# Cross-attention, routed experts, selective scan and a second expert layer

A Trainium2 kernel in raw Bass, and a series of changes to it. Each change is traced through the code, then its result is given.

The kernel runs attention over the sequences and then interleaves two jobs: a routed expert layer worked in slot tiles, and a selective scan worked in units. For each unit, Pool forms the products in `S`, ACT writes decays to PSUM `DA`, DVE scans and multiplies by `Cb`, and PE sums the states. For each tile, PE uses `TURN`, `UP` and `DOWN` (banks of `PS`), ACT applies tanh and copies results out, and DVE gates the hidden values. A combine phase then adds the expert outputs, normalises and forms second-layer logits, after which a second expert pair runs on split float32r operands. Every engine runs its own stream, and counting semaphores such as `up_ready`, `hh_ready` and `hc_ready` order them.

## The inputs

The reference program's inputs, by name, type and shape:

~~~text
x: float32 [4, 512, 512]
ctx_1024: float32 [4, 512, 256]
L0_xattn_Wq: float32 [128, 256]
L0_xattn_bq: float32 [128]
L0_xattn_Wk: float32 [128, 256]
L0_xattn_bk: float32 [128]
L0_ffn_router_w: float32 [512, 16]
L0_ffn_gate_w: float32 [16, 512, 192]
L0_ffn_up_w: float32 [16, 512, 192]
L0_ffn_down_w: float32 [16, 192, 512]
L1_xattn_in_proj_w: float32 [512, 256]
L1_xattn_conv_w: float32 [512, 1, 4]
L1_xattn_conv_b: float32 [512]
L1_xattn_x_proj_w: float32 [48, 512]
L1_xattn_dt_proj_w: float32 [512, 16]
L1_xattn_dt_proj_b: float32 [512]
L1_xattn_A_log: float32 [512, 16]
L1_xattn_D: float32 [512]
L1_ffn_gate_w: float32 [8, 512]
L1_ffn_w1: float32 [8, 512, 2048]
L1_ffn_b1: float32 [8, 2048]
L1_ffn_w2: float32 [8, 2048, 512]
L1_ffn_b2: float32 [8, 512]
~~~

## The kernel

This version passes the check below. Parts that the changes do not touch are left out, as marked.

~~~python
from contextlib import ExitStack, contextmanager
import concourse.bass as bass
from concourse import mybir
ALU = mybir.AluOpType
ACT = mybir.ActivationFunctionType
AX = mybir.AxisListType.X
F32 = mybir.dt.float32
F32R = mybir.dt.float32r
I32 = mybir.dt.int32
U32 = mybir.dt.uint32
ds = bass.ds
P = 128
EPS = 1e-5
TOP = 2
DMA = 16
PAIR = 2
WQ = 4
class Steps:
    def __init__(self, eng, sem):
        self.eng, self.sem, self.n, self.base = eng, sem, 0, 0
    def mark(self, ins):
        ins.then_inc(self.sem, 1)
        self.n += 1
    def wait(self, apart=None):
        if apart:
            apart(self.eng, self.sem, self.base + self.n)
        else:
            self.eng.wait_ge(self.sem, self.base + self.n)
    @contextmanager
    def loop(self, trips, per):
        before = self.n
        with self.eng.Fori(0, trips) as i:
            self.base = i * per
            yield i
        assert self.n - before == per, f"{self.n - before} steps in the body, not {per}"
        self.base, self.n = 0, before + trips * per
def build_program(nc, x, ctx, Wq, bq, Wk, bk, router_w, gate_w, up_w, down_w, in_w, conv_w, conv_b,
                  xp_w, dtp_w, dtp_b, A_log, D_skip, gate2_w, w1, b1, w2, b2, out):
    B, L, DM = x.shape
    C = ctx.shape[2]
    CK = C // P
    T = L // P
    NT = B * T
    K = DM // P
    E, _, F = gate_w.shape
    FH = F // 2
    NS = A_log.shape[1]
    DI = in_w.shape[0]
    DC = DI // P
    R = dtp_w.shape[1]
    TAPS = conv_w.shape[2]
    XD = R + 2 * NS
    E2, _, FF = w1.shape
    FT = FF // P
    SLOT_TILES = B * L * TOP // P + E
    SLOTS = SLOT_TILES * P
    NP = NS // PAIR
    UB = DC * NP
    HP = NP // 2
    GB = 2 * DC
    assert UB == 2 * NS and UB == GB * HP
    def place(u):
        return u // (UB // 2), u // HP % DC, u // (UB // 2) * HP + u % HP
    assert DI == DM == L and SLOT_TILES == (B - 1) * NS and F == 2 * FH and TAPS == 4 and E == NS
    def dram(name, shape):
        return nc.dram_tensor(name, shape, F32, kind="Internal").ap()
# ... lines 67 to 74 left out
    with top:
        def sem(name):
            return top.enter_context(nc.semaphore(name))
        def sb(stack, name, shape, dt=F32):
            return stack.enter_context(nc.sbuf_tensor(name, shape, dt))
        DA = [top.enter_context(nc.psum_tensor(f"decay{i}", [P, PAIR, L], F32)) for i in range(2)]
        PS = [DA[i // 2][:, i % 2, :] for i in range(4)]
        PS += [top.enter_context(nc.psum_tensor(f"bank{i}", [P, 512], F32))[:] for i in range(4, 8)]
        YS, TURN, UP, DOWN = PS[4:8]
# ... lines 84 to 101 left out
        DT = sb(a, "DT", [P, B, DC, L])
        DTU = sb(a, "DTU", [P, B, DC, L])
        U = sb(a, "U", [P, DC, L])
# ... lines 105 to 111 left out
        SC = sb(a, "SC", [P, NT, E])
# ... lines 113 to 118 left out
        XP = sb(s, "XP", [P, DC, L + TAPS - 1])
        XH = sb(s, "XH", [P, DC, L])
        ZZ = sb(s, "ZZ", [P, DC, L])
        ND = sb(s, "ND", [P, DC, L])
        RL = sb(s, "RL", [P, DC, L])
# ... lines 124 to 139 left out
        QKT = sb(q, "QKT", [P, 2, L])
        XNT = sb(q, "XNT", [P, K, L])
        ATT = sb(q, "ATT", [P, K, L])
        PR = sb(q, "PR", [P, T, L])
        X1A = sb(q, "X1A", [P, T, DM])
        XN1 = sb(q, "XN1", [P, T, DM])
        XN = sb(q, "XN", [P, T, DM])
        XB = sb(q, "XB", [P, T, DM])
# ... lines 148 to 154 left out
        S = [sb(m, f"S{j}", [P, PAIR, L]) for j in range(NP)]
# ... lines 156 to 161 left out
        IF = sb(r, "IF", [P, TOP, NT])
        OH = sb(r, "OH", [P, TOP, NT, E])
        MM = sb(r, "MM", [P, NT, E])
        PX = sb(r, "PX", [P, NT + 1, E])
        PO = sb(r, "PO", [P, NT, E])
        PSEL = sb(r, "PSEL", [P, TOP, NT, E])
# ... lines 168 to 185 left out
        tile_hot = sb(r, "tile_hot", [P, TOP, NT, SLOT_TILES])
        cmpj = tile_hot[:, 0].rearrange("p t j -> p (t j)").rearrange("p (j e) -> p j e", e=E)
        r.close()
        f = ExitStack()
        WGU = [sb(f, f"WGU{i}", [P, 2, K, F]) for i in range(2)]
        WD = [sb(f, f"WD{i}", [FH, 2, DM]) for i in range(2)]
        XG = [sb(f, f"XG{i}", [P, DM]) for i in range(2)]
        XGT = [sb(f, f"XGT{i}", [P, K, P]) for i in range(2)]
        gcol = [sb(f, f"gcol{i}", [P, 1], I32) for i in range(2)]
        TG = [sb(f, f"TG{i}", [P, F]) for i in range(2)]
        HH = [sb(f, f"HH{i}", [P, F]) for i in range(2)]
        HT = [sb(f, f"HT{i}", [FH, 2, P]) for i in range(2)]
        YT = sb(f, "YT", [P, DM])
        f.close()
        m.close()
        g = ExitStack()
        X1 = sb(g, "X1", [P, T, DM])
        X2 = [sb(g, f"X2_{i}", [P, T, DM]) for i in range(2)]
        X3 = sb(g, "X3", [P, T, DM])
        Y1 = sb(g, "Y1", [P, T, DM])
        Y2 = sb(g, "Y2", [P, T, DM])
        ZT = sb(g, "ZT", [P, T, DM])
# ... lines 208 to 231 left out
        HF = [sb(h, f"HF{i}", [P, L]) for i in range(2)]
        HFH = [sb(h, f"HFH{i}", [P, L], F32R) for i in range(2)]
        HFL = [sb(h, f"HFL{i}", [P, L], F32R) for i in range(2)]
        O = sb(h, "O", [P, T, DM])
# ... lines 236 to 238 left out
        XS = sb(h, "XS", [P, K // 2, L])
        XSH = [sb(h, f"XSH{i}", [P, K, L], F32R) for i in range(2)]
        XSL = [sb(h, f"XSL{i}", [P, K, L], F32R) for i in range(2)]
# ... lines 242 to 322 left out
        part_ready = sem("part_ready")
        x2_ready = sem("x2_ready")
        var2_ready = sem("var2_ready")
        rstd2_ready = sem("rstd2_ready")
        var3_ready = sem("var3_ready")
        rstd3_ready = sem("rstd3_ready")
        pow_done = sem("pow_done")
        zt_ready = sem("zt_ready")
        gated = sem("gated")
        gt_ready = sem("gt_ready")
        x3_ready = sem("x3_ready")
        x3_stored = sem("x3_stored")
        xn3_ready = sem("xn3_ready")
        t3_ready = sem("t3_ready")
        t3_copied = sem("t3_copied")
        xt3_stored = sem("xt3_stored")
        lg_ready = sem("lg_ready")
        lg_copied = sem("lg_copied")
        tsum_ready = sem("tsum_ready")
# ... lines 342 to 371 left out
        def wait_apart(eng, sem_, value):
            if not isinstance(value, int):
                reg = wait_regs.setdefault(eng.engine, None) or eng.alloc_register(f"wait_value_{len(wait_regs)}")
                wait_regs[eng.engine] = reg
                eng.reg_mov(reg, value)
                eng.wait_ge(const_ready, 2)
                value = reg
            eng.wait_ge(sem_, value)
        def bank(i, parts, cols):
            return PS[i][0:parts, 0:cols]
# ... lines 382 to 391 left out
        NAT_LOADS, SMALL_LOADS = 3, 11
        AHEAD = 6
        ALL = B * UB
        cuts = [AHEAD + (ALL - AHEAD) * j // SLOT_TILES for j in range(SLOT_TILES + 1)]
        def units(j):
            return list(range(HP, AHEAD)) if j < 0 else list(range(cuts[j], cuts[j + 1])) if j < SLOT_TILES else []
        def split(j):
            us = units(j)
            ends = [i + 1 for i, u in enumerate(us) if u % HP == HP - 1 and i + 1 < len(us)]
            at = ends[0] if ends else (len(us) + 1) // 2
            return us[:at], us[at:], bool(ends)
        def bu(u):
            return u // UB, u % UB
        block = top.enter_context(nc.Block())
        @block.sync
        def _(sp):
# ... lines 408 to 423 left out
            def load_x(b):
                sp.dma_start(XB[:], x[ds(b, 1)].rearrange("b (t p) d -> p (b t) d", p=P)).then_inc(xb_loaded, DMA)
# ... lines 426 to 443 left out
            sequence_transfers(B - 1, True)
            def last_use(j):
                return j // HP * (UB // 2) + (DC - 1) * HP + j % HP + 1
            def load_b(b, j):
                if not isinstance(b, int) or b:
                    sp.wait_ge(dbu_ready, b * UB + (last_use(j) - UB))
                sp.dma_start(Bb[j][:], bc_dram[ds(b, 1), j * PAIR:(j + 1) * PAIR, :].to_broadcast([P, PAIR, L])
                             ).then_inc(bb_loaded[j], DMA)
            def load_c(b, j):
                if not isinstance(b, int) or b:
                    sp.wait_ge(hc_ready, b * UB + (last_use(j) - UB))
                sp.dma_start(Cb[j][:], bc_dram[ds(b, 1), NS + j * PAIR:NS + (j + 1) * PAIR, :].to_broadcast([P, PAIR, L])
                             ).then_inc(cb_loaded[j], DMA)
            def load_u(b, c):
                if not isinstance(b, int) or b:
                    sp.wait_ge(s_summed, b * UB + ((c + 1) * HP - UB // 2))
                sp.dma_start(U[:, c, :], u_dram[ds(b, 1), :, c * L:(c + 1) * L].rearrange("b p f -> (b p) f")
                             ).then_inc(ul_loaded[c], DMA)
            def load_expert(j0, n):
                j = j0 + n
                e = sp.value_load(tile_exp[0:1, ds(j, 1)], min_val=0, max_val=E - 1)
                sp.wait_ge(up_ready, j + 1)
                w = WGU[n % 2]
                sp.dma_start(w[:, 0], gate_w[ds(e, 1)].rearrange("e (p k) f -> (e p) k f", p=P)).then_inc(gu_loaded[n % 2], DMA)
                sp.dma_start(w[:, 1], up_w[ds(e, 1)].rearrange("e (p k) f -> (e p) k f", p=P)).then_inc(gu_loaded[n % 2], DMA)
                sp.wait_ge(down_ready, j + 1)
                sp.dma_start(WD[n % 2][:], down_w[ds(e, 1)].rearrange("e (p k) d -> (e p) k d", p=FH)).then_inc(wd_loaded[n % 2], DMA)
            sp.wait_ge(bc_stored, B * DMA + DMA)
            sp.wait_ge(u_spilled, B * DMA + DMA)
            sp.wait_ge(x1_stored, B * DMA + DMA)
            sp.wait_ge(xn1_stored, B * DMA + DMA)
            sp.wait_ge(dt_ready, B)
            sp.wait_ge(score_copied, B)
            for j in range(NP):
                load_b(0, j)
                load_c(0, j)
                if j < DC:
                    load_u(0, j)
            sp.wait_ge(tex_ready, 1)
            sp.wait_ge(slots_ready, 1)
            def rows_of(j):
                lo, hi = (cuts[j - 1] if j else 0), cuts[j]
                for b in range(1, B):
                    for p in range(NP):
                        if lo < (b - 1) * UB + last_use(p) <= hi:
                            load_b(b, p)
                            load_c(b, p)
                    for c in range(DC):
                        if lo < (b - 1) * UB + UB // 2 + (c + 2) * HP <= hi:
                            load_u(b, c)
            load_expert(0, 0)
            for j in range(SLOT_TILES):
                if j + 1 < SLOT_TILES:
                    load_expert(0, j + 1)
                rows_of(j)
            def load_x1(b):
                sp.dma_start(X1[:], x1_dram[ds(b * T, T)].rearrange("t p d -> p t d")).then_inc(x1_loaded, DMA)
            def load_xs(tb, i):
                if tb + i:
                    sp.wait_ge(xs_split, 2 * tb + i)
                sp.dma_start(XS[:].rearrange("p k l -> p (k l)"), xt_dram[tb, :, i * K // 2 * L:(i + 1) * K // 2 * L]
                             ).then_inc(xs_loaded, DMA)
            def combine_transfers(b):
                if b + 2 < B:
# ... lines 508 to 530 left out
            FQ = FF // WQ
            def load_w1(k, lo, hi, done):
                sp.dma_start(W1R[:, k, :, lo:hi], w1[ds(ev[k], 1), :, lo:hi].rearrange(
                    "e (k p) f -> p (e k) f", p=P)).then_inc(done, DMA)
            def load_w2(k, lo, hi, done):
                sp.dma_start(W2R[:, k, lo // P:hi // P, :], w2[ds(ev[k], 1), lo:hi, :].rearrange(
                    "e (f p) d -> p (e f) d", p=P)).then_inc(done, DMA)
# ... lines 538 to 571 left out
        def _(pool):
# ... lines 573 to 580 left out
            pool.iota(iota_e[:], pattern=[[1, E]], base=0, channel_multiplier=0,
                      allow_small_or_imprecise_dtypes=True).then_inc(const_ready, 1)
            pool.memset(XP[:], 0.0).then_inc(const_ready, 1)
            def rstd_of(count, ready, done):
                pool.wait_ge(ready, count)
                pool.tensor_tensor(rstd[:], vare[:], minus_half[:], ALU.pow).then_inc(done, 1)
# ... lines 587 to 599 left out
            pool.iota(iota_j[:], pattern=[[1, SLOT_TILES]], base=0, channel_multiplier=0,
                      allow_small_or_imprecise_dtypes=True).then_inc(const_ready, 1)
            pool.iota(tokid[:], pattern=[[P, NT]], base=0, channel_multiplier=1,
                      allow_small_or_imprecise_dtypes=True).then_inc(const_ready, 1)
            pool.iota(iota_r[:], pattern=[[1, P]], base=0, channel_multiplier=0,
                      allow_small_or_imprecise_dtypes=True).then_inc(const_ready, 1)
            def dbu(b, u):
                _, c, j = place(u)
                if c == 0:
                    wait_apart(pool, bb_loaded[j], b * DMA + DMA)
                    if not isinstance(b, int):
                        pool.wait_ge(const_ready, 2)
                if not isinstance(b, int) or b or u >= NP:
                    wait_apart(pool, s_summed, b * UB + (u + 1 - NP))
                pool.tensor_tensor(S[u % NP][:], DTU[:, ds(b, 1), c, :].to_broadcast([P, PAIR, L]), Bb[j][:],
                                   ALU.mult).then_inc(dbu_ready, 1)
            def gather(j0, n):
                j = j0 + n
                pool.wait_ge(xgt_ready, j + 1)
                pool.tensor_copy(gcol[n % 2][:], slot_tok[:, ds(j, 1)]).then_inc(gcol_ready, 1)
                wait_apart(pool, gcol_ready, j + 1)
                pool.indirect_dma_start(out=XG[n % 2][:], out_offset=None, in_=xn_dram,
                                        in_offset=bass.IndirectOffsetOnAxis(ap=gcol[n % 2][:, 0:1], axis=0)
                                        ).then_inc(xg_loaded[n % 2], DMA)
            pool.wait_ge(hot_ready, 1)
            for u in range(AHEAD):
                dbu(0, u)
            pool.wait_ge(slots_ready, 1)
            gather(0, 0)
            gather(0, 1)
            for j in range(SLOT_TILES):
                for u in units(j):
                    dbu(*bu(u))
                if j + 2 < SLOT_TILES:
                    gather(0, j + 2)
            def gather_y(b, k, y, count):
                pool.tensor_copy(pcol[k][:], pos[:, k, ds(b * T, T)]).then_inc(pcol_ready, 1)
                wait_apart(pool, pcol_ready, count)
                for t in range(T):
                    pool.indirect_dma_start(
                        out=y[:, t, :], out_offset=None, in_=y_dram,
                        in_offset=bass.IndirectOffsetOnAxis(ap=pcol[k][:, t:t + 1], axis=0)).then_inc(y_loaded[k], DMA)
            def scale_and_shift(n, var, mean, rs, sh, ready, count, done):
                pool.wait_ge(ready, count)
                pool.tensor_tensor(rs[:], var[:], minus_half[:], ALU.pow).then_inc(pow_done, 1)
                pool.wait_ge(pow_done, n)
                pool.tensor_tensor(sh[:], mean[:], rs[:], ALU.mult).then_inc(done, 1)
            def norm_z(b):
                scale_and_shift(2 * b if b else 1, vare2[b % 2], means[b % 2], rstd2[b % 2], shift[b % 2],
                                var2_ready, b + 1, rstd2_ready)
            def combine_pool(b):
                if b + 2 < B:
                    pool.wait_ge(part_ready, (b + 2) * T)
                    gather_y(b + 2, 0, Y1, b * TOP + (2 * TOP + 1))
                if b + 1 < B:
                    norm_z(b + 1)
                if b + 2 < B:
                    pool.wait_ge(x2_ready, (b + 2) * T)
                    gather_y(b + 2, 1, Y2, b * TOP + (2 * TOP + 2))
                scale_and_shift(2 * b + 3 if b + 1 < B else 2 * B, vare3, mean3, rstd3, shift3,
                                var3_ready, b + 1, rstd3_ready)
# ... lines 661 to 684 left out
        def _(act):
            for i, (_, _, parts, dst) in enumerate(setup):
                act.wait_ge(set_t, i + 1)
                act.copy(dst, bank(4 + i % 2, parts, dst.shape[1])).then_inc(set_c, 1)
            act.wait_ge(small_loaded, SMALL_LOADS * DMA)
            act.activation(negA[:], nat_A[:], ACT.Exp).then_inc(small_ready, 1)
            act.wait_ge(small_ready, 1)
            act.mul(negA[:], negA[:], -1.0).then_inc(small_ready, 1)
            def copy_xin(b):
                for c in range(DC):
                    act.wait_ge(xin_ready, b * DC + (c + 1))
                    act.copy(XP[:, c, TAPS - 1:], PS[c][:]).then_inc(xp_ready, 1)
            def copy_t(count, dst, i):
                act.wait_ge(t_ready, count)
                act.copy(dst, PS[4 + i % 2][:].rearrange("p (k c) -> p k c", k=K)).then_inc(t_copied, 1)
            def sequence_act(b, last):
                act.wait_ge(qk_ready, b + 1)
# ... lines 702 to 717 left out
                act.wait_ge(bc_stored, b * DMA + DMA)
                act.copy(xdb[:], PS[0][0:XD, :]).then_inc(xd_copied, 1)
                for t in range(T):
                    copy_t(b * 12 + (2 * T + t + 1), XNT[:, :, t * P:(t + 1) * P], t)
# ... lines 722 to 724 left out
                act.wait_ge(abs_ready, b * DC + DC)
                act.activation(ZZ[:], ZZ[:], ACT.Exp, scale=-1.0).then_inc(z_ready, 1)
                wait_apart(act, score_ready, b + 1)
                act.copy(SC[:, ds(b * T, T), :], PS[6][:, 0:T * E].rearrange("p (t e) -> p t e", t=T)
# ... lines 729 to 740 left out
            def decay(b, u):
                _, c, j = place(u)
                if not isinstance(b, int) or b or u >= 2:
                    act.wait_ge(hc_ready, b * UB + (u - 1))
                act.copy(DA[u % 2][:, :, 0:1], zero[:])
                for i in range(PAIR):
                    ins = act.activation(
                        DA[u % 2][:, i, 1:], DT[:, ds(b, 1), c, 1:].rearrange("p b l -> p (b l)"),
                        ACT.Exp, scale=negA[:, c, j * PAIR + i:j * PAIR + i + 1])
                ins.then_inc(da_ready, 1)
            def copy_xg(j0, n):
                j = j0 + n
                act.wait_ge(xgt_ready, j + 3)
                act.copy(XGT[n % 2][:], TURN[:].rearrange("p (k t) -> p k t", k=K)).then_inc(xgt_copied, 1)
            def tanh_g(j0, n):
                act.wait_ge(up_ready, j0 + (n + 3))
                act.activation(TG[n % 2][:], UP[:, 0:F], ACT.Tanh, scale=0.5).then_inc(tg_ready, 1)
            def copy_ht(j0, n):
                act.wait_ge(ht_ready, j0 + (n + 1))
                act.copy(HT[n % 2][:], TURN[0:FH, 0:2 * P].rearrange("p (k t) -> p k t", k=2)).then_inc(ht_copied, 1)
            def copy_y(j0, n):
                j = j0 + n
                act.wait_ge(down_ready, j + 3)
                act.wait_ge(yt_stored, j * DMA + DMA)
                act.copy(YT[:], DOWN[:]).then_inc(yt_ready, 1)
            def store_y(j0, n):
                j = j0 + n
                act.wait_ge(yt_ready, j + 2)
                act.dma_start(y_dram[ds(j * P, P), :], YT[:]).then_inc(yt_stored, DMA)
            def scale_u(b, c):
                act.wait_ge(ul_loaded[c], b * DMA + DMA)
                act.activation(U[:, c, :], U[:, c, :], ACT.Copy, scale=skip[:, c:c + 1]).then_inc(us_ready, 1)
            def take_y(b, g):
                c = g % DC
                wait_apart(act, s_summed, b * UB + (g + 1) * HP)
                if g < DC:
                    act.copy(U[:, c, :], YS[:]).then_inc(y_ready, 1)
                else:
                    act.copy(DTU[:, ds(b, 1), c, :].rearrange("p b l -> p (b l)"), YS[:]).then_inc(y_ready, 1)
            def scales(us):
                for u in us:
                    b, i = bu(u)
                    if i % HP == 0 and i < UB // 2:
                        scale_u(b, i // HP)
            def take(u):
                take_y(u // UB, u % UB // HP)
# ... lines 787 to 794 left out
            take(HP - 1)
            decay(0, AHEAD - 1)
            tanh_g(0, 0)
            copy_xg(0, 1)
            decay(0, AHEAD)
            for j in range(SLOT_TILES):
                ds_ = units(j)[1:] + units(j + 1)[:1]
                decay(*bu(ds_[0]))
                copy_ht(0, j)
                if j > 1 and units(j - 2)[-1] % HP == HP - 1:
                    take(units(j - 2)[-1])
                if j:
                    copy_y(0, j - 1)
                    store_y(0, j - 1)
                if j + 1 < SLOT_TILES:
                    tanh_g(0, j + 1)
                first, _, ends = split(j - 1)
                if ends:
                    take(first[-1])
# ... lines 814 to 825 left out
            def silu_z(b):
                act.wait_ge(rstd2_ready, b + 1)
                if b:
                    act.wait_ge(gt_ready, b * T)
                for t in range(T):
                    act.activation(ZT[:, t, :], X2[b % 2][:, t, :], ACT.Silu, scale=rstd2[b % 2][:, t:t + 1],
                                   bias=shift[b % 2][:, t:t + 1]).then_inc(zt_ready, 1)
            def combine_act(b):
# ... lines 834 to 846 left out
                act.copy(logits[:, b * T:(b + 1) * T, :],
                         PS[6][:, 0:T * E2].rearrange("p (t e) -> p t e", t=T)).then_inc(lg_copied, 1)
            silu_z(0)
            for b in range(B):
# ... lines 851 to 853 left out
            act.wait_ge(b1_t, 1)
            act.copy(b1T[:], PS[6][:, 0:TOP * FT].rearrange("p (k f) -> p k f", k=TOP)).then_inc(b1_ready, 1)
            act.wait_ge(b1_ready, 1)
            with act.Fori(0, B) as tb:
                with act.Fori(0, TOP) as e:
                    it = act.snap(tb * (TOP * FT) + e * FT)
                    def split_w1(f):
                        if f == 0:
                            act.wait_ge(w1_head, e * DMA + DMA)
                        elif f == 1 or f % (FT // WQ) == 0:
                            act.wait_ge(w1_loaded[f // (FT // WQ)], e * DMA + DMA)
                        act.wait_ge(up2_ready, it + (f + 1))
                        act.copy(W1H[f % 2][:], W1R[:, ds(e, 1), :, f * P:(f + 1) * P].rearrange(
                            "p e k f -> p (e k) f")).then_inc(w1h_ready, 1)
                    def split_w2(f):
                        if f == 0:
                            act.wait_ge(w2_head, e * DMA + DMA)
                        elif f == 1 or f % (FT // WQ) == 0:
                            act.wait_ge(w2_loaded[f // (FT // WQ)], e * DMA + DMA)
                        act.wait_ge(down2_done, it + (f + 1))
                        act.copy(W2H[f % 2][:], W2R[:, ds(e, 1), f, :].rearrange("p e d -> p (e d)")
                                 ).then_inc(w2h_ready, 1)
                    def gelu(f):
                        wait_apart(act, up2_ready, it + (f + 3))
                        act.activation(HF[f % 2][:], PS[4 + f % 2][:], ACT.Gelu_apprx_tanh,
                                       bias=b1T[:, ds(e, 1), f:f + 1].rearrange("p e f -> p (e f)")).then_inc(hf_ready, 1)
# ... lines 880 to 888 left out
        def _(dve):
# ... lines 890 to 907 left out
            def layernorm_x(b):
                dve.wait_ge(xb_loaded, b * DMA + DMA)
                layernorm(XB, XN, b * 2 + 1, var_ready, rstd_ready, xn_ready)
            def softmax(b):
                def row_max(t):
                    dve.wait_ge(e_ready, b * T + (t + 1))
                    step.mark(dve.tensor_reduce(nmax[:, t:t + 1], PS[6 + t % 2][:], AX, ALU.max))
                    step.wait()
                    dve.tensor_scalar(nneg[:, t:t + 1], nmax[:, t:t + 1], -1.0, None, ALU.mult).then_inc(nneg_ready, 1)
                def normalize(t):
                    dve.wait_ge(exp_ready, b * T + (t + 1))
                    step.mark(dve.reciprocal(rinv[:, t:t + 1], rsum[:, t:t + 1]))
                    step.wait()
                    dve.tensor_scalar(PR[:, t, :], PR[:, t, :], rinv[:, t:t + 1], None, ALU.mult).then_inc(p_ready, 1)
# ... lines 922 to 941 left out
            def positive_part(b):
                for c in range(DC):
                    dve.wait_ge(dtp_ready, b * DC + (c + 1))
                    dve.tensor_scalar(RL[:, c, :], PS[c][:], dtB[:, c:c + 1], 0.0, ALU.add, ALU.max).then_inc(r_ready, 1)
# ... lines 946 to 976 left out
            def do(ins):
                step.mark(ins)
                step.wait()
# ... lines 980 to 999 left out
            do(ins)
            dve.tensor_tensor(MM[:], OH[:, 0], OH[:, 1], ALU.add).then_inc(mask_ready, 1)
            dve.wait_ge(ex_ready, 1)
            do(dve.tensor_scalar(den[:], ex[:], 1.0, None, ALU.add))
# ... lines 1004 to 1030 left out
            do(dve.tensor_scalar(texf[:], texf[:], float(E - 1), None, ALU.min))
            dve.tensor_copy(tile_exp[:], texf[:]).then_inc(tex_ready, 1)
            do(dve.tensor_scalar(jq[:], posf[:], -(P - 1) / 2, 1 / P, ALU.add, ALU.mult))
            do(dve.tensor_copy(jqi[:], jq[:]))
# ... lines 1035 to 1044 left out
            for k in range(TOP):
                dve.tensor_tensor(
                    tile_hot[:, k], tile_hot[:, k], tokid[:].rearrange("p (t o) -> p t o", o=1).to_broadcast([P, NT, SLOT_TILES]),
                    ALU.mult).then_inc(hot_ready, 1)
            def scan(b, u):
                dve.wait_ge(da_ready, b * UB + (u + 1))
                dve.wait_ge(dbu_ready, b * UB + (u + 1))
                flat = DA[u % 2][:].rearrange("p i l -> p (i l)")
                dve.tensor_tensor_scan(flat, flat, S[u % NP][:].rearrange("p i l -> p (i l)"), 0.0,
                                       ALU.mult, ALU.add).then_inc(scan_done, 1)
            def read_out(b, u):
                _, c, j = place(u)
                if c == 0:
                    dve.wait_ge(cb_loaded[j], b * DMA + DMA)
                dve.wait_ge(scan_done, b * UB + (u + 1))
                dve.tensor_tensor(S[u % NP][:], DA[u % 2][:], Cb[j][:], ALU.mult).then_inc(hc_ready, 1)
            def gate_h(j0, n):
                dve.wait_ge(tg_ready, j0 + (n + 1))
                dve.scalar_tensor_tensor(TG[n % 2][:], TG[n % 2][:], 1.0, UP[:, 0:F], ALU.add,
                                         ALU.mult).then_inc(gg_ready, 1)
            def finish_h(j0, n):
                dve.wait_ge(gg_ready, j0 + (n + 1))
                dve.scalar_tensor_tensor(HH[n % 2][:], TG[n % 2][:], 0.5, UP[:, F:2 * F], ALU.mult,
                                         ALU.mult).then_inc(hh_ready, 1)
            for u in range(AHEAD):
                scan(0, u)
                read_out(0, u)
                if u == 1:
                    dve.wait_ge(slots_summed, 1)
                    dve.tensor_copy(slot_tok[:], TURN[:, 0:SLOT_TILES]).then_inc(slots_ready, 1)
            gate_h(0, 0)
            finish_h(0, 0)
            for j in range(SLOT_TILES):
                for i, u in enumerate(units(j)):
                    scan(*bu(u))
                    if i == 1 and j + 1 < SLOT_TILES:
                        gate_h(0, j + 1)
                    read_out(*bu(u))
                    if i == 1 and j + 1 < SLOT_TILES:
                        finish_h(0, j + 1)
            def statistics(src, var, mean, ready):
                for t in range(T):
                    ins = dve.bn_stats(stats[:, t, :], src[:, t, :])
                step.mark(ins)
                step.wait()
                for t in range(T):
                    ins = dve.bn_aggr(mv[:, t, :], stats[:, t, :])
                step.mark(ins)
                step.wait()
                dve.tensor_scalar(mean[:].rearrange("p (t o) -> p t o", o=1), mv[:, :, 0:1], -1.0, None, ALU.mult)
                dve.tensor_scalar(var[:].rearrange("p (t o) -> p t o", o=1), mv[:, :, 1:2], EPS, None,
                                  ALU.add).then_inc(ready, 1)
            def add_first(b):
                dve.wait_ge(x1_loaded, b * DMA + DMA)
                dve.wait_ge(y_loaded[0], b * (T * DMA) + T * DMA)
                for t in range(T):
                    dve.scalar_tensor_tensor(X1[:, t, :], Y1[:, t, :], rwt[:, 0, b * T + t:b * T + t + 1], X1[:, t, :],
                                             ALU.mult, ALU.add).then_inc(part_ready, 1)
            def add_second(b):
                dve.wait_ge(y_loaded[1], b * (T * DMA) + T * DMA)
                for t in range(T):
                    dve.wait_ge(part_ready, b * T + (t + 1))
                    dve.scalar_tensor_tensor(X2[b % 2][:, t, :], Y2[:, t, :], rwt[:, 1, b * T + t:b * T + t + 1], X1[:, t, :],
                                             ALU.mult, ALU.add).then_inc(x2_ready, 1)
                dve.wait_ge(x2_ready, b * T + T)
                statistics(X2[b % 2], vare2[b % 2], means[b % 2], var2_ready)
            def combine(b):
# ... lines 1112 to 1116 left out
                for t in range(T):
                    dve.wait_ge(gt_ready, b * T + (t + 1))
                    dve.tensor_tensor(X3[:, t, :].rearrange("p (c d) -> p c d", c=DC),
                                      PS[t][:].rearrange("p (c d) -> p c d", c=DC),
                                      DTU[:, b, :, t * P:(t + 1) * P], ALU.mult).then_inc(gated, 1)
                for t in range(T):
                    dve.wait_ge(gated, b * T + (t + 1))
                    dve.tensor_tensor(X3[:, t, :], X3[:, t, :], X2[b % 2][:, t, :], ALU.add).then_inc(x3_ready, 1)
                dve.wait_ge(x3_ready, b * T + T)
                statistics(X3, vare3, mean3, var3_ready)
                if b + 2 < B:
                    add_first(b + 2)
            def split_x(tb, i):
                if tb >= 2:
                    dve.wait_ge(up2_ready, (tb - 1) * (TOP * FT) + 2)
                hi, lo = (w[tb % 2][:, ds(i * (K // 2), K // 2), :] for w in (XSH, XSL))
                dve.wait_ge(xs_loaded, i * DMA + (2 * tb + 1) * DMA)
                dve.tensor_copy(hi, XS[:]).then_inc(xsh_ready, 1)
                dve.wait_ge(xsh_ready, i + (2 * tb + 1))
                dve.tensor_tensor(lo, XS[:], hi.bitcast(F32), ALU.subtract).then_inc(xs_split, 1)
            add_first(0)
            add_second(0)
# ... lines 1139 to 1144 left out
            dve.tensor_reduce(tsum[:].rearrange("p (e o) -> p e o", o=1), logits[:].rearrange("p t e -> p e t"), AX,
                              ALU.add).then_inc(tsum_ready, 1)
            dve.wait_ge(lsum_ready, 1)
            do(dve.tensor_copy(lsum[:], PS[7][:, 0:E2]))
# ... lines 1149 to 1167 left out
            dve.tensor_tensor(rwf[:], lsel[:], lme[:].rearrange("p (o t) -> p o t", o=1).to_broadcast([P, TOP, NT]),
                              ALU.mult).then_inc(rwf_ready, 1)
            dve.sem_inc(y2_added, 1)
            for tb in range(B):
# ... lines 1172 to 1195 left out
        def _(pe):
# ... lines 1197 to 1210 left out
            def in_proj(b):
                for c in range(DC):
                    for k in range(CK):
                        ins = pe.matmul(PS[c][:], inT[:, k, c * P:(c + 1) * P], ctxT[:, k, ds(b * L, L)],
                                        start=(k == 0), stop=(k == CK - 1))
                    ins.then_inc(xin_ready, 1)
            def four_transposes(src, i, count):
                for k in range(K):
                    ins = pe.transpose(PS[4 + i % 2][:, k * P:(k + 1) * P], src[:, k * P:(k + 1) * P], ident[:])
                ins.then_inc(count, 1)
            def sequence_pe(b, last):
# ... lines 1222 to 1226 left out
                def turn_values(t):
                    if t >= 2:
                        pe.wait_ge(t_copied, b * 12 + (t - 1))
                    four_transposes(XN[:, t, :], t, t_ready)
# ... lines 1231 to 1234 left out
                for t in range(T):
                    if t >= 2:
                        pe.wait_ge(exp_ready, b * T + (t - 1))
                    pe.matmul(PS[6 + t % 2][:], QKT[:, 0, t * P:(t + 1) * P], QKT[:, 1, :],
                              start=True, stop=True).then_inc(e_ready, 1)
                for t in range(2, T):
                    turn_values(t)
# ... lines 1242 to 1258 left out
                for c in range(DC):
                    pe.matmul(PS[c][:], dtpT[:, c * P:(c + 1) * P], xdb[0:R, :],
                              start=True, stop=True).then_inc(dtp_ready, 1)
                pe.wait_ge(xn1_ready, b + 1)
                for t in range(T):
# ... lines 1264 to 1282 left out
            pe.matmul(DOWN[:, 0:NT * E], ones[:], MM[:].rearrange("p t e -> p (t e)"), start=True,
                      stop=True).then_inc(rank_ready, 1)
            pe.wait_ge(hot_ready, 1 + TOP)
            for i in range(TOP * NT):
# ... lines 1287 to 1293 left out
            def add_states(b, u):
                half, c, _ = place(u)
                i0, st = u % HP, S[u % NP]
                pe.wait_ge(hc_ready, b * UB + (u + 1))
                if i0 == 0 and not (isinstance(b, int) and b * UB + u == 0):
                    pe.wait_ge(y_ready, b * GB + u // HP)
                for i in range(PAIR):
                    for t in range(T):
# ... lines 1302 to 1311 left out
            def turn_x(j0, n):
                xg = XG[n % 2][:].rearrange("p (q k) -> p k q", k=K)
                pe.wait_ge(xg_loaded[n % 2], block_of(j0, DMA) + (n // 2 + 1) * DMA)
                if isinstance(j0, int) and j0 + n == 1:
                    pe.wait_ge(xgt_copied, 1)
                elif not (isinstance(j0, int) and j0 + n == 0):
                    pe.wait_ge(ht_copied, j0 + (n - 1))
                for k in range(K):
                    ins = pe.transpose(TURN[:, k * P:(k + 1) * P], xg[:, k, :], ident[:])
                ins.then_inc(xgt_ready, 1)
            def up(j0, n):
                pe.wait_ge(xgt_copied, j0 + (n + 1))
                pe.wait_ge(gu_loaded[n % 2], block_of(j0, 2 * DMA) + (n // 2 + 1) * 2 * DMA)
                for k in range(K):
                    ins = pe.matmul(UP[:, 0:2 * F].rearrange("p (g f) -> p g f", g=2), XGT[n % 2][:, k, :],
                                    WGU[n % 2][:, :, k, :], start=(k == 0), stop=(k == K - 1))
                ins.then_inc(up_ready, 1)
            def turn_h(j0, n, last):
                hh = HH[n % 2][:].rearrange("p (q k) -> p k q", k=2)
                pe.wait_ge(hh_ready, j0 + (n + 1))
                if not last:
                    pe.wait_ge(xgt_copied, j0 + (n + 2))
                for k in range(2):
                    ins = pe.transpose(TURN[0:FH, k * P:(k + 1) * P], hh[:, k, :], ident[:])
                ins.then_inc(ht_ready, 1)
            def down(j0, n):
                pe.wait_ge(ht_copied, j0 + (n + 1))
                pe.wait_ge(wd_loaded[n % 2], block_of(j0, DMA) + (n // 2 + 1) * DMA)
                pe.wait_ge(yt_ready, j0 + (n + 1))
                for k in range(2):
                    ins = pe.matmul(DOWN[:], HT[n % 2][:, k, :], WD[n % 2][:, k, :], start=(k == 0), stop=(k == 1))
                ins.then_inc(down_ready, 1)
            def block_of(j0, per):
                return j0 * (per // 2)
# ... lines 1346 to 1365 left out
            def turn_gated(b):
                for c in range(DC):
                    pe.wait_ge(zt_ready, b * DC + (c + 1))
                    for t in range(T):
                        ins = pe.transpose(PS[t][:, c * P:(c + 1) * P], ZT[:, c, t * P:(t + 1) * P], ident[:])
                        if c == DC - 1:
                            ins.then_inc(gt_ready, 1)
            def logits_of(b, t):
                pe.wait_ge(t3_copied, b * T + t + 1)
                for k in range(K):
                    ins = pe.matmul(PS[6][:, t * E2:(t + 1) * E2], XT3[:, k, t * P:(t + 1) * P], gate2T[:, k, :],
                                    start=(k == 0), stop=(k == K - 1))
                return ins
            def combine_pe(b):
                if b + 1 < B:
                    pe.wait_ge(gated, b * T + T)
                    turn_gated(b + 1)
                if b:
                    pe.wait_ge(lg_copied, b)
                for t in range(T):
                    pe.wait_ge(xn3_ready, b * T + (t + 1))
                    if t >= 2:
                        pe.wait_ge(t3_copied, b * T + (t - 1))
                    four_transposes(ZN3[:, t, :], t, t3_ready)
                    if t:
                        logits_of(b, t - 1)
                logits_of(b, T - 1).then_inc(lg_ready, 1)
            pe.wait_ge(y_ready, B * GB)
            pe.sem_inc(t3_ready, T)
            turn_gated(0)
            for b in range(B):
                combine_pe(b)
            pe.wait_ge(tsum_ready, 1)
            pe.matmul(PS[7][:, 0:E2], ones[:], tsum[:], start=True, stop=True).then_inc(lsum_ready, 1)
            pe.wait_ge(b1_loaded, TOP * DMA)
            for k in range(TOP):
                ins = pe.transpose(PS[6][:, k * FT:(k + 1) * FT], b1n[:, k, :], ident[0:FT, 0:FT])
            ins.then_inc(b1_t, 1)
            pe.sem_inc(up2_ready, 2)
            pe.sem_inc(down2_done, 2)
            def expert_products(tb, half):
                wait_apart(pe, xs_split, tb * 2 + 2)
                with pe.Fori(0, TOP) as e:
                    it = pe.snap(tb * (TOP * FT) + e * FT)
                    def up(f):
                        pe.wait_ge(w1l_ready, it + (f + 1))
                        for k in range(K):
                            for i, (w, v) in enumerate(((W1H, XSH), (W1H, XSL), (W1L, XSH))):
                                ins = pe.matmul(PS[4 + f % 2][:], w[f % 2][:, k, :], v[half][:, k, :],
                                                start=(k == 0 and i == 0), stop=(k == K - 1 and i == 2))
                        ins.then_inc(up2_ready, 1)
                    def down(f):
                        pe.wait_ge(hfl_ready, it + (f + 1))
                        pe.wait_ge(w2l_ready, it + (f + 1))
                        if f == 0:
                            pe.wait_ge(y2_added, tb * TOP + e + 1)
                        for t in range(T):
                            for i, (u_, w) in enumerate(((HFH, W2H), (HFH, W2L), (HFL, W2H))):
                                ins = pe.matmul(PS[t][:], u_[f % 2][:, t * P:(t + 1) * P], w[f % 2][:],
                                                start=(f == 0 and i == 0), stop=(f == FT - 1 and i == 2))
                        ins.then_inc(down2_done, 1)
# ... lines 1427 to 1434 left out
_INS = ['x', 'ctx_1024', 'L0_xattn_Wq', 'L0_xattn_bq', 'L0_xattn_Wk', 'L0_xattn_bk', 'L0_ffn_router_w',
# ... lines 1436 to 1438 left out
def kernel(**inputs):
# ... lines 1440 to 1445 left out
    for name in _INS:
        a = _np.ascontiguousarray(inputs[name])
        arrays[f"in_{name}"] = a
        args.append(nc.dram_tensor(f"in_{name}", a.shape, _mybir.dt.from_np(a.dtype), kind="ExternalInput").ap())
    args.append(nc.dram_tensor("out_x", inputs["x"].shape, _mybir.dt.float32, kind="ExternalOutput").ap())
# ... lines 1451 to 1454 left out
~~~

## The check

Each version is built for the chip and then run in the instruction-level simulator with its race detector on. The run must end, and the outputs must be finite and agree with the reference within bounds. A version can fail by a data race (a PSUM bank conflict among them), a semaphore race, a deadlock, NaN or inf, wrong values, a read of memory that it has not written, or a refusal by the build. The simulator fills memory that was never written with NaN and refuses most reads of bytes that still belong to an earlier tile.

## Change 1, to the kernel above

~~~diff
--- before.py
+++ after.py
@@ -1376,6 +1376,9 @@
                     ins = pe.matmul(PS[6][:, t * E2:(t + 1) * E2], XT3[:, k, t * P:(t + 1) * P], gate2T[:, k, :],
                                     start=(k == 0), stop=(k == K - 1))
                 return ins
+            def keep_busy(n, spare=PS[7]):
+                for _ in range(n):
+                    pe.matmul(spare[:, E2:E2 + P], ident[:], ones[:], start=True, stop=True)
             def combine_pe(b):
                 if b + 1 < B:
                     pe.wait_ge(gated, b * T + T)
@@ -1383,6 +1386,8 @@
                 if b:
                     pe.wait_ge(lg_copied, b)
                 for t in range(T):
+                    if b == B - 1:
+                        keep_busy(2 if t else 24)
                     pe.wait_ge(xn3_ready, b * T + (t + 1))
                     if t >= 2:
                         pe.wait_ge(t3_copied, b * T + (t - 1))
~~~

The change adds keep_busy, which issues matmuls of ident and ones into PS[7][:, E2:E2 + P], and calls it before each xn3_ready wait of the last sequence in combine_pe. Two things are to be checked: whether the last read of DOWN by copy_y is ordered before the first such matmul, and whether no result still needed lies in the columns of PS[7] that keep_busy writes.

`DOWN` is `PS[7]`. ACT runs `copy_y` in its tile section, ahead of `silu_z(0)` and the combine loop, and `store_y` holds that stream with `act.wait_ge(yt_ready, j + 2)` until the copy has finished. At `b == B - 1`, PE first passes `pe.wait_ge(lg_copied, b)`, which needs B - 1 logits copies that ACT makes in its combine loop. The reads of `DOWN` are therefore over before the first of the 24 + 3 x 2 = 30 matmuls.

The 30 matmuls write columns E2 to E2 + P - 1 of bank 7. In this phase `turn_gated` uses banks 0 to 3, `four_transposes` banks 4 and 5, and `logits_of` bank 6, so bank 7 holds nothing awaited. Its next result is `pe.matmul(PS[7][:, 0:E2], ones[:], tsum[:], start=True, stop=True)`, in other columns and later on PE.

DVE reads that result only after `dve.wait_ge(lsum_ready, 1)`. The Trainium skill's TensorE page has matmuls complete in program order, so all 30 have ended by then.

Verdict: it passes the check.

Result: the version passed the check.

## Change 2, on top of change 1

~~~diff
--- before.py
+++ after.py
@@ -1376,9 +1376,9 @@
                     ins = pe.matmul(PS[6][:, t * E2:(t + 1) * E2], XT3[:, k, t * P:(t + 1) * P], gate2T[:, k, :],
                                     start=(k == 0), stop=(k == K - 1))
                 return ins
-            def keep_busy(n, spare=PS[7]):
+            def keep_busy(n):
                 for _ in range(n):
-                    pe.matmul(spare[:, E2:E2 + P], ident[:], ones[:], start=True, stop=True)
+                    pe.matmul(PS[7][:, E2:E2 + P], ident[:], ones[:], start=True, stop=True)
             def combine_pe(b):
                 if b + 1 < B:
                     pe.wait_ge(gated, b * T + T)
@@ -1400,8 +1400,10 @@
             turn_gated(0)
             for b in range(B):
                 combine_pe(b)
+            keep_busy(4)
             pe.wait_ge(tsum_ready, 1)
             pe.matmul(PS[7][:, 0:E2], ones[:], tsum[:], start=True, stop=True).then_inc(lsum_ready, 1)
+            keep_busy(24)
             pe.wait_ge(b1_loaded, TOP * DMA)
             for k in range(TOP):
                 ins = pe.transpose(PS[6][:, k * FT:(k + 1) * FT], b1n[:, k, :], ident[0:FT, 0:FT])
~~~

The change fixes PS[7] as the target of keep_busy and calls it twice more, four matmuls before the tsum_ready wait and 24 after the matmul that signals lsum_ready. Two things are to be checked: whether the four earlier matmuls leave the sum in PS[7][:, 0:E2] correct, and whether no keep_busy matmul accesses bank PS[7] while the vector engine copies PS[7][:, 0:E2] into lsum.

The four matmuls of `keep_busy(4)` write columns E2 to E2 + P - 1 of `PS[7]`. The sum goes to columns 0 to E2 - 1 afterwards, on the same engine and with `start=True`, so it overwrites rather than accumulates. These four leave the sum correct, and in PE order they end before it does.

The sum's matmul carries `.then_inc(lsum_ready, 1)`. `keep_busy(24)` comes straight after it, and PE's next wait, `pe.wait_ge(b1_loaded, TOP * DMA)`, stands behind all 24. On DVE, `dve.wait_ge(lsum_ready, 1)` releases `do(dve.tensor_copy(lsum[:], PS[7][:, 0:E2]))` as soon as the sum is done. From that moment PE writes bank 7 on partitions 0 to 127 and DVE reads the same bank on the same partitions, with no semaphore between them.

The columns are disjoint, but the Trainium skill's PSUM page makes the unit bank by quadrant: a TensorE write beside a VectorE read there collides whichever columns are touched, and the read can return wrong data.

Verdict: it fails with a data race.

Result: the version failed with a data race.

~~~text
PsumBankConflict: PSUM bank conflict (core 0): DVE READ(bank7) and the earlier PE WRITE(bank7) both use PSUM bank 7, partitions 0-31, and nothing orders them: the earlier instruction is PE instruction #2422 and engine DVE is only synchronized with PE instructions through #2413. Two engines may not access one 2048-byte PSUM bank within the same 32-partition quadrant at the same time, reads included and whether or not their bytes overlap (here partitions 0-127 on PE and 0-127 on DVE): the bank is one single-ported RAM per partition and the hardware does not arbitrate. On trn2 the NEFF runs to completion and NRT reports TRAINIUM_NC_ERROR_TYPE_PSUM_COLLISION (NRT_EXEC_COMPLETED_WITH_ERR, code 1004), a colliding read can return corrupted data and a colliding Activation or DVE write is mostly dropped; measured for every pairing of a PE write, an Activation read or write and a DVE read or write in one block, clean across quadrants and across banks. Order the two with a semaphore wait, or put them on different banks. (neuron-cc's scheduler fences such pairs, in a pass concourse does not run; Tile serializes the accesses to each PSUM bank.)
[cut]
~~~

## Change 3, to the kernel above

~~~diff
--- before.py
+++ after.py
@@ -192,8 +192,7 @@
         XG = [sb(f, f"XG{i}", [P, DM]) for i in range(2)]
         XGT = [sb(f, f"XGT{i}", [P, K, P]) for i in range(2)]
         gcol = [sb(f, f"gcol{i}", [P, 1], I32) for i in range(2)]
-        TG = [sb(f, f"TG{i}", [P, F]) for i in range(2)]
-        HH = [sb(f, f"HH{i}", [P, F]) for i in range(2)]
+        GU = [sb(f, f"GU{i}", [P, 2, F]) for i in range(2)]
         HT = [sb(f, f"HT{i}", [FH, 2, P]) for i in range(2)]
         YT = sb(f, "YT", [P, DM])
         f.close()
@@ -329,6 +328,7 @@
         pow_done = sem("pow_done")
         zt_ready = sem("zt_ready")
         gated = sem("gated")
+        gu_copied = sem("gu_copied")
         gt_ready = sem("gt_ready")
         x3_ready = sem("x3_ready")
         x3_stored = sem("x3_stored")
@@ -613,6 +613,9 @@
                     wait_apart(pool, s_summed, b * UB + (u + 1 - NP))
                 pool.tensor_tensor(S[u % NP][:], DTU[:, ds(b, 1), c, :].to_broadcast([P, PAIR, L]), Bb[j][:],
                                    ALU.mult).then_inc(dbu_ready, 1)
+            def gate_by_up(j):
+                pool.wait_ge(gu_copied, j + 1)
+                pool.tensor_tensor(GU[j % 2][:, 0], GU[j % 2][:, 0], GU[j % 2][:, 1], ALU.mult).then_inc(gg_ready, 1)
             def gather(j0, n):
                 j = j0 + n
                 pool.wait_ge(xgt_ready, j + 1)
@@ -630,6 +633,7 @@
             for j in range(SLOT_TILES):
                 for u in units(j):
                     dbu(*bu(u))
+                gate_by_up(j)
                 if j + 2 < SLOT_TILES:
                     gather(0, j + 2)
             def gather_y(b, k, y, count):
@@ -754,7 +758,8 @@
                 act.copy(XGT[n % 2][:], TURN[:].rearrange("p (k t) -> p k t", k=K)).then_inc(xgt_copied, 1)
             def tanh_g(j0, n):
                 act.wait_ge(up_ready, j0 + (n + 3))
-                act.activation(TG[n % 2][:], UP[:, 0:F], ACT.Tanh, scale=0.5).then_inc(tg_ready, 1)
+                act.copy(GU[n % 2][:].rearrange("p g f -> p (g f)"), UP[:, 0:2 * F]).then_inc(gu_copied, 1)
+                act.activation(UP[:, 0:F], UP[:, 0:F], ACT.Tanh, scale=0.5).then_inc(tg_ready, 1)
             def copy_ht(j0, n):
                 act.wait_ge(ht_ready, j0 + (n + 1))
                 act.copy(HT[n % 2][:], TURN[0:FH, 0:2 * P].rearrange("p (k t) -> p k t", k=2)).then_inc(ht_copied, 1)
@@ -762,7 +767,7 @@
                 j = j0 + n
                 act.wait_ge(down_ready, j + 3)
                 act.wait_ge(yt_stored, j * DMA + DMA)
-                act.copy(YT[:], DOWN[:]).then_inc(yt_ready, 1)
+                act.activation(YT[:], DOWN[:], ACT.Copy, scale=0.5).then_inc(yt_ready, 1)
             def store_y(j0, n):
                 j = j0 + n
                 act.wait_ge(yt_ready, j + 2)
@@ -1058,13 +1063,10 @@
                     dve.wait_ge(cb_loaded[j], b * DMA + DMA)
                 dve.wait_ge(scan_done, b * UB + (u + 1))
                 dve.tensor_tensor(S[u % NP][:], DA[u % 2][:], Cb[j][:], ALU.mult).then_inc(hc_ready, 1)
-            def gate_h(j0, n):
+            def finish_h(j0, n):
                 dve.wait_ge(tg_ready, j0 + (n + 1))
-                dve.scalar_tensor_tensor(TG[n % 2][:], TG[n % 2][:], 1.0, UP[:, 0:F], ALU.add,
-                                         ALU.mult).then_inc(gg_ready, 1)
-            def finish_h(j0, n):
                 dve.wait_ge(gg_ready, j0 + (n + 1))
-                dve.scalar_tensor_tensor(HH[n % 2][:], TG[n % 2][:], 0.5, UP[:, F:2 * F], ALU.mult,
+                dve.scalar_tensor_tensor(GU[n % 2][:, 0], UP[:, 0:F], 1.0, GU[n % 2][:, 0], ALU.add,
                                          ALU.mult).then_inc(hh_ready, 1)
             for u in range(AHEAD):
                 scan(0, u)
@@ -1072,16 +1074,13 @@
                 if u == 1:
                     dve.wait_ge(slots_summed, 1)
                     dve.tensor_copy(slot_tok[:], TURN[:, 0:SLOT_TILES]).then_inc(slots_ready, 1)
-            gate_h(0, 0)
             finish_h(0, 0)
             for j in range(SLOT_TILES):
                 for i, u in enumerate(units(j)):
                     scan(*bu(u))
                     if i == 1 and j + 1 < SLOT_TILES:
-                        gate_h(0, j + 1)
+                        finish_h(0, j + 1)
                     read_out(*bu(u))
-                    if i == 1 and j + 1 < SLOT_TILES:
-                        finish_h(0, j + 1)
             def statistics(src, var, mean, ready):
                 for t in range(T):
                     ins = dve.bn_stats(stats[:, t, :], src[:, t, :])
@@ -1327,7 +1326,7 @@
                                     WGU[n % 2][:, :, k, :], start=(k == 0), stop=(k == K - 1))
                 ins.then_inc(up_ready, 1)
             def turn_h(j0, n, last):
-                hh = HH[n % 2][:].rearrange("p (q k) -> p k q", k=2)
+                hh = GU[n % 2][:, 0].rearrange("p (q k) -> p k q", k=2)
                 pe.wait_ge(hh_ready, j0 + (n + 1))
                 if not last:
                     pe.wait_ge(xgt_copied, j0 + (n + 2))
~~~

The change replaces TG and HH with GU, copies UP into GU, writes the tanh back into UP, multiplies gate by up on Pool, and moves the factor 0.5 to copy_y. Two things are to be checked: whether the copy in tanh_g has finished reading UP before the activation overwrites UP[:, 0:F], and whether gate_by_up can always signal gg_ready without depending on the finish_h that waits for it.

In `tanh_g`, ACT issues `act.copy(GU[n % 2][:].rearrange("p g f -> p (g f)"), UP[:, 0:2 * F])` and then `act.activation(UP[:, 0:F], UP[:, 0:F], ACT.Tanh, scale=0.5)`. The first reads columns 0 to 2F - 1 of `UP`; the second writes columns 0 to F - 1, which the first also reads. The copy raises `gu_copied`, but the only wait on that semaphore is Pool's, in `gate_by_up`. The wait on `up_ready` above both instructions orders PE's product before them and says nothing about the pair.

What remains is their place on one queue. The Trainium skill's ScalarE page states that back-to-back ACTIVATEs overlap by about 93 ns, so starting second is not starting after the first has finished. The tanh write into `UP[:, 0:F]` is unordered against the copy's read of the gate columns, already at tile 0.

`gate_by_up` waits for `gu_copied`, raised by ACT, and has no wait on `hh_ready` of its own. The fault is met earlier, inside `tanh_g`.

Verdict: it fails with a data race.

Result: the version failed with a data race.

~~~text
RaceCondition: Single-core race (core 0)
WRITE(bank6) without proper synchronization with prior op READ(bank6) which is Activation instruction #164, but this WRITE is only synchronized with Activation instructions through #159.
Prior Instruction I-2761 : ACT TensorCopy wait:S[up_ready]>=3 out=[dt.float32@GU0_set:[[384, 128], [1, 384]]] in=[dt.float32@bank6_set:[[512, 128], [1, 384]]]  update:S[gu_copied]++1
Current Instruction I-2762 : ACT Activation out=[dt.float32@bank6_set:[[512, 128], [1, 192]]] in=[dt.float32@bank6_set:[[512, 128], [1, 192]], 0, 0.5, 0] func=ActivationFunctionType.Tanh  update:S[tg_ready]++1
~~~

## Change 4, to the kernel above

~~~diff
--- before.py
+++ after.py
@@ -762,7 +762,7 @@
                 j = j0 + n
                 act.wait_ge(down_ready, j + 3)
                 act.wait_ge(yt_stored, j * DMA + DMA)
-                act.copy(YT[:], DOWN[:]).then_inc(yt_ready, 1)
+                act.activation(YT[:], DOWN[:], ACT.Copy, scale=0.5).then_inc(yt_ready, 1)
             def store_y(j0, n):
                 j = j0 + n
                 act.wait_ge(yt_ready, j + 2)
~~~

The change replaces the plain copy of DOWN into YT in copy_y with a Copy activation that scales by 0.5, under the same waits and the same yt_ready increment. Two things are to be checked: whether the factors applied in gate_h, finish_h and copy_y together give the expert output the scale of the reference, and whether the activation reads DOWN and writes YT over the same extents as before.

`tanh_g` stores tanh(g / 2), through `scale=0.5`. `gate_h` adds 1.0 and multiplies by `UP[:, 0:F]`, giving g(1 + tanh(g / 2)), which is twice silu(g). `finish_h` multiplies `TG` by 0.5 and by `UP[:, F:2 * F]`, so `HH` already holds silu(g) times up at full scale. `turn_h` and `copy_ht` only move it, and `down` is linear in it, so `DOWN` holds the expert output itself. The added `scale=0.5` in `copy_y` has no factor of 2 left to cancel, and `YT` becomes half the output.

The extents are unchanged: `DOWN[:]` is read whole and `YT[:]` written whole, under the same waits and with one `yt_ready` increment. Every slot row is written, each one halved.

`store_y` puts those rows in `y_dram`, and `add_first` and `add_second` weight them with `rwt` and add them to `X1`. `X2` therefore carries half of the expert contribution. `combine` adds `X2` to `X3` unnormalised, so the missing half travels on towards the output.

Verdict: it gives wrong values.

Result: the version gave wrong values.

~~~text
output 0 (4, 512, 512): relative error 2.876e-01 (under 2e-2 is asked for); farthest at (3, 446, 408): 182.41632080078125 for 424.5455322265625
~~~

## Change 5, on top of change 1

~~~diff
--- before.py
+++ after.py
@@ -1386,8 +1386,6 @@
                 if b:
                     pe.wait_ge(lg_copied, b)
                 for t in range(T):
-                    if b == B - 1:
-                        keep_busy(2 if t else 24)
                     pe.wait_ge(xn3_ready, b * T + (t + 1))
                     if t >= 2:
                         pe.wait_ge(t3_copied, b * T + (t - 1))
@@ -1400,8 +1398,10 @@
             turn_gated(0)
             for b in range(B):
                 combine_pe(b)
+            keep_busy(4)
             pe.wait_ge(tsum_ready, 1)
             pe.matmul(PS[7][:, 0:E2], ones[:], tsum[:], start=True, stop=True).then_inc(lsum_ready, 1)
+            keep_busy(24, PS[0])
             pe.wait_ge(b1_loaded, TOP * DMA)
             for k in range(TOP):
                 ins = pe.transpose(PS[6][:, k * FT:(k + 1) * FT], b1n[:, k, :], ident[0:FT, 0:FT])
~~~

The change removes the keep_busy calls from combine_pe and adds four matmuls into PS[7] before the tsum_ready wait and 24 into PS[0] after the matmul that signals lsum_ready. Two things are to be checked: whether the last read of DOWN by copy_y precedes the four matmuls into PS[7], and whether every read of PS[0] by combine has finished before the 24 begin.

ACT's tile section holds `copy_y`, and each `store_y` there waits on `yt_ready` until the copy of `DOWN` is complete. `silu_z(0)` and the combine loop come later on ACT. PE reaches `keep_busy(4)` after `combine_pe(B - 1)`, whose `pe.wait_ge(lg_copied, b)` needs logits copies from that later loop. The reads of `PS[7]` are past. The four matmuls use columns from E2 up, and the sum into `PS[7][:, 0:E2]` follows on PE with `start=True`, so DVE's copy after `lsum_ready` finds bank 7 idle.

The 24 matmuls go to bank 0, which is not the bank DVE is then copying. `combine` reads `PS[t]` in the multiply that raises `gated`, and holds DVE at `dve.wait_ge(gated, b * T + (t + 1))` before its adds and statistics. The reduction over all `logits` that raises `tsum_ready` is further along DVE, and PE passes `pe.wait_ge(tsum_ready, 1)` before the 24. Bank 0's reads are finished. Later, `down` opens `PS[0]` with `start` true at f = 0, on PE itself, so nothing of the 24 is accumulated.

Verdict: it passes the check.

Result: the version passed the check.
